# A change to a kernel

A Trainium2 kernel in Tile for eight cores. Each change is traced through the code before it is run; then its result is given, and at the end why.

## The inputs

From the reference program:

~~~python
kernel_name = 'mk_hybrid_d1_jaxref_r8_65bfdd'
~~~

The reference program's inputs, by name, type and shape, before any split over the cores:

~~~text
L0_attn_a_u: bfloat16 [2, 512, 256]
L0_attn_a_W_in: bfloat16 [1288, 256]
L0_attn_a_conv_w: bfloat16 [768, 1, 4]
L0_attn_a_conv_b: bfloat16 [768]
L0_attn_a_dt_bias: bfloat16 [8]
L0_attn_a_A_log: bfloat16 [8]
L0_attn_a_D: bfloat16 [8]
L0_attn_a_norm_w: bfloat16 [512]
L0_attn_a_W_out: bfloat16 [256, 512]
L0_attn_b_Wq: bfloat16 [256, 256]
L0_attn_b_bq: bfloat16 [256]
L0_attn_b_Wk: bfloat16 [256, 256]
L0_attn_b_bk: bfloat16 [256]
L0_attn_b_Wv: bfloat16 [256, 256]
L0_attn_b_bv: bfloat16 [256]
L0_attn_b_Wo: bfloat16 [256, 256]
L0_attn_b_bo: bfloat16 [256]
L0_attn_b_pk: bfloat16 [1, 4, 256]
L0_attn_b_pv: bfloat16 [1, 4, 256]
L0_ffn_Wr: bfloat16 [256, 8]
L0_ffn_br: bfloat16 [8]
L0_ffn_W1: bfloat16 [256, 1024]
L0_ffn_b1: bfloat16 [1024]
L0_ffn_W2: bfloat16 [1024, 256]
L0_ffn_b2: bfloat16 [256]
L0_ffn_A1: bfloat16 [8, 16, 256]
L0_ffn_B1: bfloat16 [8, 1024, 16]
L0_ffn_A2: bfloat16 [8, 16, 1024]
L0_ffn_B2: bfloat16 [8, 256, 16]
~~~

## The kernel

This version passes the check below.

~~~python
import concourse.bass as bass
import concourse.tile as tile
from contextlib import ExitStack
from concourse import mybir
from concourse.kernels.custom_comms.mesh import (
    tile_mesh_allgather_device,
    tile_mesh_alltoall_device,
)
BF = mybir.dt.bfloat16
HF = mybir.dt.float16
F32 = mybir.dt.float32
I32 = mybir.dt.int32
U32 = mybir.dt.uint32
ALU = mybir.AluOpType
ACT = mybir.ActivationFunctionType
AX = mybir.AxisListType
NEG = -1.0e30
NEGA = -30000.0
OFF = {3: 0, 2: 516, 0: 1024, 1: 1156}
MAN_DVE = {mybir.EngineType.PE, mybir.EngineType.Activation, mybir.EngineType.DVE}
GROUPS = [list(range(8))]
def input_shard_spec():
    hp = ("core_a", "core_b")
    return {
        "L0_attn_a_dt_bias": (hp,),
        "L0_attn_a_A_log": (hp,),
        "L0_attn_a_D": (hp,),
    }
def kernel(tc, ins, outs):
    nc = tc.nc
    g = lambda n: ins[n]
    out = outs[0]
    with (
        tc.tile_pool(name="cst", bufs=1) as cst,
        tc.tile_pool(name="wrk", bufs=2) as wrk,
        nc.allow_non_contiguous_dma(reason="small vectors"),
        nc.allow_low_precision(reason="bf16 operands"),
        tc.manual_schedule(engines=MAN_DVE),
    ):
        body(tc, nc, ins, out, cst, wrk)
def body(tc, nc, ins, out, cst, wrk):
    T = lambda shape, dt, name: cst.tile(shape, dt, name=name)
    pools = {}
    stack = ExitStack()
    stack2 = ExitStack()
    def open_psum(**bufs):
        stack.close()
        for n, k in bufs.items():
            pools[n] = stack.enter_context(tc.tile_pool(name="psum_" + n, bufs=k, space=bass.MemoryType.PSUM))
    def PS(shape, dt=F32):
        return pools["one"].tile(shape, dt, name="ps", tag="ps")
    open_psum(one=8)
    early = ExitStack()
    mam = early.enter_context(tc.tile_pool(name="mam", bufs=1))
    TM = lambda shape, dt, name: mam.tile(shape, dt, name=name)
    V, S, G, PE, SY = nc.vector, nc.scalar, nc.gpsimd, nc.tensor, nc.sync
    pid = nc.sync.partition_id()
    hp = pid // 2
    bb = pid % 2
    def ld(shape, src, name, eng=None):
        t = T(shape, BF, name)
        (eng or SY).dma_start(out=t[:], in_=src)
        return t
    u = ins["L0_attn_a_u"]
    W_in = ins["L0_attn_a_W_in"]
    cwd = ins["L0_attn_a_conv_w"]
    cbd = ins["L0_attn_a_conv_b"]
    u_sb = TM([128, 4, 256], BF, "u_sb")
    win = TM([128, 4, 256], BF, "win")
    S.dma_start(out=win[:, 1:3, :], in_=W_in[1024:1280, :].rearrange("(c p) d -> p c d", p=128))
    cw = T([128, 3, 4], BF, "cw")
    S.dma_start(out=cw[:, 1:3, :], in_=cwd[512:768, 0, :].rearrange("(c p) k -> p c k", p=128))
    for jj in range(2):
        SY.dma_start(out=u_sb[:, 2 * jj:2 * jj + 2, :], in_=u[bass.ds(bb, 1), 256 * jj:256 * jj + 256, :].rearrange("b (j p) d -> p (b j) d", p=128))
    SY.dma_start(out=win[:, 0, :], in_=W_in[bass.ds(hp * 128 + 512, 128), :])
    SY.dma_start(out=win[:, 3, :], in_=W_in[bass.ds(hp * 128, 128), :])
    wdt = ld([2, 256], W_in[bass.ds(hp * 2 + 1280, 2), :], "wdt")
    SY.dma_start(out=cw[:, 0, :], in_=cwd[bass.ds(hp * 128, 128), 0, :])
    hv = T([128, 2, 2], BF, "hv")
    SY.dma_start(out=hv[:, 0, :], in_=ins["L0_attn_a_dt_bias"][:].unsqueeze(0).to_broadcast([128, 2]))
    SY.dma_start(out=hv[:, 1, :], in_=ins["L0_attn_a_A_log"][:].unsqueeze(0).to_broadcast([128, 2]))
    cb = T([128, 3], BF, "cb")
    SY.dma_start(out=cb[:, 1:3], in_=cbd[512:768].rearrange("(c p) -> p c", p=128))
    SY.dma_start(out=cb[:, 0:1], in_=cbd[bass.ds(hp * 128, 128)].unsqueeze(1))
    dvec = T([128, 1], BF, "dvec")
    for h in range(2):
        SY.dma_start(out=dvec[64 * h:64 * h + 64, :], in_=ins["L0_attn_a_D"][h:h + 1].unsqueeze(0).to_broadcast([64, 1]))
    wo_n = ld([128, 2, 512], ins["L0_attn_a_W_out"].rearrange("(c p) f -> p c f", p=128), "wo_n")
    nw = ld([128, 4], ins["L0_attn_a_norm_w"].rearrange("(c p) -> p c", p=128), "nw")
    x0 = T([128, 256], BF, "x0")
    SY.dma_start(out=x0[:], in_=u[:, :, :].rearrange("b (j k) d -> (b j) k d", j=4)[:, bass.ds(pid * 16, 16), :])
    wr = ld([128, 2, 8], ins["L0_ffn_Wr"].rearrange("(c p) e -> p c e", p=128), "wr")
    br = ld([1, 8], ins["L0_ffn_br"][:].unsqueeze(0), "br")
    a1n = ld([128, 256], ins["L0_ffn_A1"].rearrange("e r d -> (e r) d"), "a1n")
    b1n = ld([128, 8, 128], ins["L0_ffn_B1"].rearrange("e (p q) r -> p e (q r)", q=8), "b1n")
    a2n = ld([128, 1024], ins["L0_ffn_A2"].rearrange("e r f -> (e r) f"), "a2n")
    b2n = ld([128, 8, 32], ins["L0_ffn_B2"].rearrange("e (p q) r -> p e (q r)", q=2), "b2n")
    w1 = ld([128, 2, 1024], ins["L0_ffn_W1"].rearrange("(c p) f -> p c f", p=128), "w1")
    w2 = ld([128, 8, 256], ins["L0_ffn_W2"].rearrange("(p q) d -> p q d", q=8), "w2")
    b1 = ld([128, 8], ins["L0_ffn_b1"].rearrange("(p q) -> p q", q=8), "b1")
    b2 = ld([1, 256], ins["L0_ffn_b2"][:].unsqueeze(0), "b2")
    wq, wk, wv, wo = [ld([128, 2, 256], ins["L0_attn_b_" + n].rearrange("(c p) f -> p c f", p=128), "w_" + n) for n in ("Wq", "Wk", "Wv", "Wo")]
    bqk = T([128, 3, 2], BF, "bqk")
    for i, n in enumerate(("bq", "bk", "bv")):
        SY.dma_start(out=bqk[:, i, :], in_=ins["L0_attn_b_" + n].rearrange("(c p) -> p c", p=128))
    bo = ld([1, 256], ins["L0_attn_b_bo"][:].unsqueeze(0), "bo")
    pk = ld([4, 256], ins["L0_attn_b_pk"][0], "pk")
    pv = ld([4, 256], ins["L0_attn_b_pv"][0], "pv")
    bvr = ld([4, 256], ins["L0_attn_b_bv"][:].unsqueeze(0).to_broadcast([4, 256]), "bvr")
    ones_f = T([128, 128], F32, "ones_f")
    G.memset(ones_f[:], 1.0)
    id_f = T([128, 128], F32, "id_f")
    G.affine_select(out=id_f[:], in_=ones_f[:], pattern=[[-1, 128]], compare_op=ALU.is_equal, fill=0.0, base=0, channel_multiplier=1)
    zeros = T([128, 512], BF, "zeros")
    V.memset(zeros[:], 0.0)
    pidv = nc.vector.partition_id()
    eps = T([128, 1], F32, "eps")
    V.memset(eps[:], 1e-5)
    inv512 = T([128, 1], BF, "inv512")
    V.memset(inv512[:], 1.0 / 512)
    ident = T([128, 128], BF, "ident")
    V.tensor_copy(out=ident[:], in_=id_f[:])
    identh = T([128, 128], HF, "identh")
    V.tensor_copy(out=identh[:], in_=id_f[:])
    xbc = TM([128, 3, 516], HF, "xbc")
    V.memset(xbc[:, :, 0:3], 0.0)
    ones_b = T([128, 256], BF, "ones_b")
    V.memset(ones_b[:], 1.0)
    tri_f = T([128, 128], F32, "tri_f")
    G.affine_select(out=tri_f[:], in_=ones_f[:], pattern=[[1, 128]], compare_op=ALU.is_ge, fill=0.0, base=0, channel_multiplier=-1)
    mneg = T([128, 128], BF, "mneg")
    G.affine_select(out=mneg[:], in_=zeros[:, 0:128], pattern=[[1, 128]], compare_op=ALU.is_ge, fill=NEG, base=0, channel_multiplier=-1)
    S.preload_act_table_set("natural_log_exp_and_others")
    cdiag = [T([128, 4, 128], BF, f"cdiag{c}") for c in range(3)]
    for c in (1, 2, 0):
        G.tensor_tensor(out=cdiag[c][:], in0=ident[:].unsqueeze(1).to_broadcast([128, 4, 128]), in1=cw[:, c, :].unsqueeze(2).to_broadcast([128, 4, 128]), op=ALU.mult)
    ddiag = T([128, 128], BF, "ddiag")
    G.tensor_scalar(out=ddiag[:], in0=ident[:], scalar1=dvec[:], scalar2=None, op0=ALU.mult)
    def spin(n, w=512):
        d = PS([128, 512])
        for _ in range(n):
            PE.matmul(d[:, 0:w], lhsT=zeros[:, 0:128], rhs=zeros[:, 0:w], start=True, stop=True)
    def rsqrt_eps(out_ap, in_ap, tmp, scale=1.0):
        S.activation(out=tmp, in_=in_ap, func=ACT.Ln, bias=eps[:], scale=scale)
        S.activation(out=out_ap, in_=tmp, func=ACT.Exp, scale=-0.5)
    def tr(out_ps, in_ap):
        idt = identh if in_ap.dtype == HF else ident
        PE.transpose(out=out_ps, in_=in_ap, identity=idt[: in_ap.shape[0], : in_ap.shape[0]])
    spin(10)
    st = T([128, 4, 6], F32, "st1")
    mv = T([128, 4, 2], F32, "mv1")
    for j in range(4):
        V.bn_stats(out=st[:, j, :], in_=u_sb[:, j, :])
    for j in range(4):
        V.bn_aggr(out=mv[:, j, :], in_=st[:, j, :])
    lnv = T([128, 4], F32, "lnv")
    rs1 = T([128, 4], F32, "rs1")
    rsqrt_eps(rs1[:], mv[:, :, 1], lnv[:])
    aexp = T([128, 2], F32, "aexp")
    S.activation(out=aexp[:], in_=hv[:, 1, :], func=ACT.Exp)
    winT = TM([128, 2, 4, 128], BF, "winT")
    pw_ = [PS([128, 4, 128], BF) for _ in range(2)]
    for c in (1, 2, 0, 3):
        for dh in range(2):
            tr(pw_[dh][:, c, :], win[:, c, dh * 128:(dh + 1) * 128])
    wdtT = T([128, 2, 2], BF, "wdtT")
    pwd = PS([128, 2, 2], BF)
    for dh in range(2):
        tr(pwd[:, dh, :], wdt[:, dh * 128:(dh + 1) * 128])
    for dh in range(2):
        S.copy(out=winT[:, dh], in_=pw_[dh][:])
    S.copy(out=wdtT[:], in_=pwd[:])
    spin(3)
    xn = TM([128, 4, 256], HF, "xn")
    xnT = TM([128, 2, 512], HF, "xnT")
    px = [PS([128, 4, 128], HF) for _ in range(2)]
    for j in range(4):
        V.tensor_scalar(out=xn[:, j, :], in0=u_sb[:, j, :], scalar1=mv[:, j, 0:1], scalar2=rs1[:, j:j + 1], op0=ALU.subtract, op1=ALU.mult)
        for dh in range(2):
            tr(px[dh][:, j, :], xn[:, j, dh * 128:(dh + 1) * 128])
    S.copy(out=xnT[:, 0, :], in_=px[0][:].rearrange("p j t -> p (j t)"))
    V.tensor_copy(out=xnT[:, 1, :], in_=px[1][:].rearrange("p j t -> p (j t)"))
    pdt = PS([128, 4, 2])
    for j in range(4):
        for dh in range(2):
            PE.matmul(pdt[:, j, :], lhsT=xnT[:, dh, j * 128:(j + 1) * 128], rhs=wdtT[:, dh, :], start=dh == 0, stop=dh == 1)
    pz = PS([128, 512])
    pp_ = {}
    for c in (1, 2, 0, 3):
        p = pp_[c] = pz if c == 3 else PS([128, 512])
        for dh in range(2):
            PE.matmul(p[:], lhsT=winT[:, dh, c, :], rhs=xnT[:, dh, :], start=dh == 0, stop=dh == 1)
    dtb = T([128, 4, 2], F32, "dtb")
    V.tensor_tensor(out=dtb[:], in0=pdt[:], in1=hv[:, 0, :].unsqueeze(1).to_broadcast([128, 4, 2]), op=ALU.add)
    nabs = T([128, 4, 2], F32, "nabs")
    V.scalar_tensor_tensor(out=nabs[:], in0=dtb[:], scalar=-1.0, in1=dtb[:], op0=ALU.mult, op1=ALU.min)
    e_ = T([128, 4, 2], F32, "e_")
    S.activation(out=e_[:], in_=nabs[:], func=ACT.Exp)
    l_ = T([128, 4, 2], F32, "l_")
    S.activation(out=l_[:], in_=e_[:], func=ACT.Ln, bias=1.0)
    V.tensor_copy(out=xbc[:, 1, 3:515], in_=pp_[1][:])
    S.copy(out=xbc[:, 2, 3:515], in_=pp_[2][:])
    ser = T([128, 4, 2], F32, "ser")
    V.tensor_scalar(out=ser[:], in0=e_[:], scalar1=-0.5, scalar2=1.0, op0=ALU.mult, op1=ALU.add)
    V.tensor_tensor(out=ser[:], in0=ser[:], in1=e_[:], op=ALU.mult)
    V.tensor_tensor(out=l_[:], in0=ser[:], in1=l_[:], op=ALU.max)
    dts = T([128, 4, 2], F32, "dts")
    V.scalar_tensor_tensor(out=dts[:], in0=dtb[:], scalar=0.0, in1=l_[:], op0=ALU.max, op1=ALU.add)
    adt = T([128, 4, 2], F32, "adt")
    V.scalar_tensor_tensor(out=adt[:], in0=dts[:], scalar=-1.0, in1=aexp[:].unsqueeze(1).to_broadcast([128, 4, 2]), op0=ALU.mult, op1=ALU.mult)
    V.tensor_copy(out=xbc[:, 0, 3:515], in_=pp_[0][:])
    act = TM([128, 3, 512], HF, "act")
    def conv(c):
        p = PS([128, 512])
        for k in range(4):
            PE.matmul(p[:], lhsT=cdiag[c][:, k, :], rhs=xbc[:, c, k:k + 512], start=k == 0, stop=k == 3)
        S.activation(out=act[:, c, :], in_=p[:], func=ACT.Silu, bias=cb[:, c:c + 1])
    zs = TM([128, 512], HF, "zs")
    S.activation(out=zs[:], in_=pz[:], func=ACT.Silu)
    conv(1)
    conv(2)
    conv(0)
    pcum = PS([128, 4, 2])
    PE.matmul(pcum[:], lhsT=tri_f[:], rhs=adt[:], start=True, stop=False)
    for i in range(3):
        n = 3 - i
        PE.matmul(pcum[:, i + 1:4, :], lhsT=ones_f[:], rhs=adt[:, i:i + 1, :].to_broadcast([128, n, 2]), start=False, stop=i == 2)
    cum = T([128, 4, 2], F32, "cum")
    V.tensor_copy(out=cum[:], in_=pcum[:])
    ncum = T([128, 4, 2], F32, "ncum")
    V.tensor_scalar(out=ncum[:], in0=cum[:], scalar1=-1.0, scalar2=None, op0=ALU.mult)
    S.preload_act_table_set("natural_log_exp_and_others")
    ee = TM([128, 2, 2560], BF, "ee")
    dd = TM([128, 4, 128], F32, "dd")
    pcs = [PS([128, 4, 128]) for _ in range(2)]
    pc0 = PS([128, 4, 128])
    def offd(h, i):
        S.activation(out=ee[:, h, 512 * i + (i + 1) * 128:512 * i + 512].rearrange("p (j t) -> p j t", t=128), in_=pcs[h][:, i + 1:, :], func=ACT.Exp, bias=ncum[:, i, h:h + 1])
    for dst, h in ((pc0, 0), (pcs[0], 0)):
        for j in range(4):
            PE.transpose(out=dst[:, j, :], in_=cum[:, j, h:h + 1].to_broadcast([128, 128]), identity=id_f[:])
    for i in range(4):
        V.scalar_tensor_tensor(out=dd[:, i, :], in0=pc0[:, i, :], scalar=ncum[:, i, 0:1], in1=mneg[:], op0=ALU.add, op1=ALU.min)
    for i in range(3):
        offd(0, i)
    S.activation(out=ee[:, 0, :].rearrange("p (i x) -> p i x", x=640)[:, :, 0:128], in_=dd[:], func=ACT.Exp)
    pga, pgb, pgc = PS([128, 512]), PS([128, 512]), PS([128, 512])
    pg = [pga[:], pgb[:, 0:384], pgc[:, 0:256], pgb[:, 384:512]]
    for i in range(4):
        PE.matmul(pg[i], lhsT=act[:, 1, i * 128:(i + 1) * 128], rhs=act[:, 2, i * 128:], start=True, stop=True, skip_group_check=True)
    xt = TM([128, 4, 2, 64], BF, "xt")
    p = PS([128, 4, 128], HF)
    for j in range(4):
        tr(p[:, j, :], act[:, 0, j * 128:(j + 1) * 128])
    for j in range(4):
        PE.transpose(out=pcs[1][:, j, :], in_=cum[:, j, 1:2].to_broadcast([128, 128]), identity=id_f[:])
    pcd = PS([128, 4, 128])
    PE.matmul(pcd[:], lhsT=ident[:], rhs=mneg[:].unsqueeze(1).to_broadcast([128, 4, 128]), start=True, stop=False, skip_group_check=True)
    for i in range(4):
        PE.matmul(pcd[:, i, :], lhsT=cum[:, i, 1:2].to_broadcast([128, 128]), rhs=id_f[:], start=False, stop=True, skip_group_check=True)
    for i in range(4):
        if i < 3:
            offd(1, i)
        S.activation(out=ee[:, 1, 640 * i:640 * i + 128], in_=pcd[:, i, :], func=ACT.Exp, bias=ncum[:, i, 1:2])
    V.tensor_tensor(out=xt[:], in0=p[:].rearrange("p j (h q) -> p j h q", h=2), in1=dts[:].unsqueeze(3).to_broadcast([128, 4, 2, 64]), op=ALU.mult)
    woT = T([128, 4, 256], HF, "woT")
    nwf = T([128, 4], F32, "nwf")
    G.tensor_copy(out=nwf[:], in_=nw[:])
    pwo = PS([128, 4, 2, 128], BF)
    for c in range(4):
        for e in range(2):
            tr(pwo[:, c, e, :], wo_n[:, e, c * 128:(c + 1) * 128])
    for c in range(4):
        S.activation(out=woT[:, c, :], in_=pwo[:, c].rearrange("p e t -> p (e t)"), func=ACT.Copy, scale=nwf[:, c:c + 1])
    mt = TM([128, 2, 4, 512], BF, "mt")
    py = PS([128, 512])
    PE.matmul(py[:], lhsT=ddiag[:], rhs=act[:, 0, :], start=True, stop=False, skip_group_check=True)
    for h in range(2):
        for i in range(4):
            V.tensor_tensor(out=mt[:, h, i, i * 128:], in0=pg[i], in1=ee[:, h, i * 640:i * 512 + 512], op=ALU.mult)
            PE.matmul(py[64 * h:64 * h + 64, i * 128:], lhsT=xt[:, i, h, :], rhs=mt[:, h, i, i * 128:], start=False, stop=i == 3, skip_group_check=True)
    yg = T([128, 8, 64], HF, "yg")
    V.tensor_tensor(
        out=yg[:].rearrange("p r (j i) -> p j r i", j=4),
        in0=py[:].rearrange("p (j r i) -> p j r i", j=4, r=8),
        in1=zs[:].rearrange("p (j r i) -> p j r i", j=4, r=8),
        op=ALU.mult)
    yr = T([128, 8, 64], HF, "yr")
    tile_mesh_alltoall_device(tc, yr[:], yg[:], replica_groups=GROUPS)
    early.close()
    att = stack2.enter_context(tc.tile_pool(name="att", bufs=1))
    TA = lambda shape, dt, name: att.tile(shape, dt, name=name)
    b1q = T([128, 8, 128], BF, "b1q")
    G.tensor_copy(out=b1q[:].rearrange("p q (e r) -> p e q r", e=8), in_=b1n[:].rearrange("p e (q r) -> p e q r", q=8))
    b2q = T([128, 2, 128], BF, "b2q")
    G.tensor_copy(out=b2q[:].rearrange("p q (e r) -> p e q r", e=8), in_=b2n[:].rearrange("p e (q r) -> p e q r", q=2))
    a1T = T([128, 2, 128], BF, "a1T")
    b2T = T([128, 256], BF, "b2T")
    pkT = T([128, 2, 4], BF, "pkT")
    p = PS([128, 5, 128], BF)
    for dh in range(2):
        tr(p[:, dh, :], a1n[:, dh * 128:(dh + 1) * 128])
        tr(p[:, 2 + dh, :], b2q[:, dh, :])
        tr(p[:, 4, dh * 4:dh * 4 + 4], pk[:, dh * 128:(dh + 1) * 128])
    S.copy(out=a1T[:], in_=p[:, 0:2, :])
    S.activation(out=b2T[:].rearrange("p (d q) -> p q d", q=2), in_=p[:, 2:4, :], func=ACT.Copy, scale=2.0)
    S.copy(out=pkT[:], in_=p[:, 4, 0:8].rearrange("p (a b) -> p a b", a=2))
    a2T = T([128, 8, 128], BF, "a2T")
    b1T = T([128, 8, 128], BF, "b1T")
    p = PS([128, 8, 128], BF)
    for k in range(8):
        tr(p[:, k, :], b1q[:, k, :])
    S.activation(out=b1T[:], in_=p[:], func=ACT.Copy, scale=2.0)
    p = PS([128, 8, 128], BF)
    for k in range(8):
        tr(p[:, k, :], a2n[:].rearrange("p (f q) -> p q f", q=8)[:, k, :])
    S.copy(out=a2T[:], in_=p[:])
    w1v = w1[:].rearrange("p c (f q) -> p c q f", q=8)
    vpre = T([4, 256], HF, "vpre")
    G.tensor_tensor(out=vpre[:], in0=pv[:], in1=bvr[:], op=ALU.subtract)
    sq = T([128, 8, 64], BF, "sq")
    V.tensor_tensor(out=sq[:], in0=yr[:], in1=yr[:], op=ALU.mult)
    bm = T([128, 8], BF, "bm")
    bm0 = T([128, 8], BF, "bm0")
    G.affine_select(out=bm0[:], in_=ones_b[:, 0:8], pattern=[[-16, 8]], compare_op=ALU.is_ge, fill=0.0, base=0, channel_multiplier=1)
    G.affine_select(out=bm[:], in_=bm0[:], pattern=[[16, 8]], compare_op=ALU.is_ge, fill=0.0, base=15, channel_multiplier=-1)
    sel = T([128, 16], BF, "sel")
    V.tensor_reduce(out=sel[:], in_=ident[:].rearrange("p (h i) -> p i h", i=16), op=ALU.add, axis=AX.X)
    rp_i = T([128, 1], I32, "rp_i")
    G.iota(rp_i[:], pattern=[[0, 1]], base=0, channel_multiplier=1)
    rp_a = T([128, 1], I32, "rp_a")
    V.tensor_scalar(out=rp_a[:], in0=rp_i[:], scalar1=15, scalar2=None, op0=ALU.bitwise_and)
    rowp = T([128, 1], F32, "rowp")
    V.tensor_copy(out=rowp[:], in_=rp_a[:])
    xio = T([128, 240], F32, "xio")
    G.iota(xio[:], pattern=[[1, 240]], base=-112, channel_multiplier=0, allow_small_or_imprecise_dtypes=True)
    big = T([128, 240], BF, "big")
    V.tensor_scalar(out=big[:], in0=xio[:], scalar1=rowp[:], scalar2=NEGA, op0=ALU.is_gt, op1=ALU.mult)
    maskr = T([128, 128], BF, "maskr")
    V.tensor_copy(out=maskr[:], in_=big[:, bass.ds(112 - 16 * pidv, 128)])
    io8 = T([128, 8, 16], BF, "io8")
    G.iota(io8[:], pattern=[[1, 8], [0, 16]], base=0, channel_multiplier=0, allow_small_or_imprecise_dtypes=True)
    okt = T([128, 8], F32, "okt")
    G.iota(okt[:], pattern=[[16, 8]], base=0, channel_multiplier=0, allow_small_or_imprecise_dtypes=True)
    okb = T([128, 8], F32, "okb")
    V.tensor_scalar(out=okb[:], in0=okt[:], scalar1=rowp[:], scalar2=59.5, op0=ALU.add, op1=ALU.is_lt)
    okr = T([128, 1], F32, "okr")
    V.tensor_copy(out=okr[:], in_=okb[:, bass.ds(pidv, 1)])
    i8 = T([128, 8, 8], F32, "i8")
    G.iota(i8[:], pattern=[[0, 8], [1, 8]], base=0, channel_multiplier=0, allow_small_or_imprecise_dtypes=True)
    kW = T([128, 2, 4], F32, "kW")
    for j in range(4):
        G.memset(kW[:, :, j], (128 * (j + 1) + 4) / 2 - 59.5)
    kM = T([128, 2, 4], F32, "kM")
    for j in range(4):
        G.memset(kM[:, :, j], (128 * (j + 1) + 4) / (1 if j < 2 else 2) - 63)
    bmh = T([128, 4, 8, 16], HF, "bmh")
    G.tensor_copy(out=bmh[:], in_=bm[:].unsqueeze(1).unsqueeze(3).to_broadcast([128, 4, 8, 16]))
    hb = [T([128, 2, 8], F32, f"hb{x}") for x in range(2)]
    for x in range(2):
        G.memset(hb[x][:, 0], -1.0e30)
        G.memset(hb[x][:, 1], 1.0e30)
    pss = PS([128, 1])
    po = PS([128, 256])
    sqv = sq[:].rearrange("p (c b) t -> p c (b t)", b=2)
    yrv = yr[:].rearrange("p (c b) t -> p c (b t)", b=2)
    for c in range(4):
        PE.matmul(po[:], lhsT=yrv[:, c], rhs=woT[:, c, :], start=c == 0, stop=c == 3)
    for c in range(4):
        PE.matmul(pss[:], lhsT=sqv[:, c], rhs=inv512[:], start=c == 0, stop=c == 3)
    spin(6)
    lns = T([128, 1], F32, "lns")
    rs2 = T([128, 1], F32, "rs2")
    rsqrt_eps(rs2[:], pss[:], lns[:])
    x1 = T([128, 256], F32, "x1")
    V.scalar_tensor_tensor(out=x1[:], in0=po[:], scalar=rs2[:], in1=x0[:], op0=ALU.mult, op1=ALU.add)
    def layernorm_T(x, tag, n):
        st = T([128, 6], F32, "st" + tag)
        mv = T([128, 2], F32, "mv" + tag)
        V.bn_stats(out=st[:], in_=x[:])
        V.bn_aggr(out=mv[:], in_=st[:])
        lv = T([128, 1], F32, "lv" + tag)
        rs = T([128, 1], F32, "rs" + tag)
        rsqrt_eps(rs[:], mv[:, 1:2], lv[:])
        xn = T([128, 256], HF, "xn" + tag)
        V.tensor_scalar(out=xn[:], in0=x[:], scalar1=mv[:, 0:1], scalar2=rs[:], op0=ALU.subtract, op1=ALU.mult)
        spin(n)
        p = PS([128, 2, 128], HF)
        for dh in range(2):
            tr(p[:, dh, :], xn[:, dh * 128:(dh + 1) * 128])
        xT = T([128, 2, 128], HF, "xT" + tag)
        V.tensor_copy(out=xT[:], in_=p[:])
        return xT
    def ffn(x, tag):
        xT = layernorm_T(x, tag, 6 if tag == "a" else 4)
        pl = PS([128, 8])
        PE.matmul(pl[:], lhsT=ones_b[0:1, 0:128], rhs=br[:], start=True, stop=False)
        for dh in range(2):
            PE.matmul(pl[:], lhsT=xT[:, dh, :], rhs=wr[:, dh, :], start=False, stop=dh == 1)
        top = T([128, 8], F32, "top" + tag)
        V.max(out=top[:], in_=pl[:])
        nm = T([128, 1], F32, "nm" + tag)
        V.tensor_scalar(out=nm[:], in0=top[:, 0:1], scalar1=-1.0, scalar2=None, op0=ALU.mult)
        idx = T([128, 8], U32, "idx" + tag)
        V.max_index(out=idx[:], in_max=top[:], in_values=pl[:])
        idf = T([128, 2], F32, "idf" + tag)
        V.tensor_copy(out=idf[:], in_=idx[:, 0:2])
        oh = T([128, 2, 128], BF, "oh" + tag)
        for k in range(2):
            V.tensor_scalar(out=oh[:, k, :], in0=io8[:].rearrange("p e r -> p (e r)"), scalar1=idf[:, k:k + 1], scalar2=None, op0=ALU.is_equal)
        et = T([128, 8], F32, "et" + tag)
        se = T([128, 1], F32, "se" + tag)
        S.activation(out=et[:], in_=top[:], func=ACT.Exp, bias=nm[:], accum_out=se[:])
        rse = T([128, 1], F32, "rse" + tag)
        V.reciprocal(out=rse[:], in_=se[:])
        w = T([128, 2], HF, "w" + tag)
        V.tensor_scalar(out=w[:], in0=et[:, 0:2], scalar1=rse[:], scalar2=None, op0=ALU.mult)
        pt1 = PS([128, 128])
        for dh in range(2):
            PE.matmul(pt1[:], lhsT=a1T[:, dh, :], rhs=xT[:, dh, :], start=dh == 0, stop=dh == 1)
        pt1s = T([128, 128], HF, "pt1s" + tag)
        S.copy(out=pt1s[:], in_=pt1[:])
        phs = []
        pmw = PS([128, 2, 128])
        for q in range(8):
            if q == 5:
                for k in range(2):
                    PE.matmul(pmw[:, k, :], lhsT=oh[:, k, :], rhs=ident[:], start=k == 0, stop=True, skip_group_check=True)
            if q % 2 == 0:
                pq = PS([128, 2, 2, 128])
            phs.append(pq[:, q % 2])
            for dh in range(2):
                PE.matmul(phs[q], lhsT=w1v[:, dh, q, :], rhs=xT[:, dh, :].unsqueeze(1).to_broadcast([128, 2, 128]), start=(dh == 0 and q % 2 == 0), stop=False, skip_group_check=True)
        pwb = PS([128, 2, 128])
        for k in range(2):
            PE.matmul(pwb[:, k, :], lhsT=w[:, k:k + 1].to_broadcast([128, 128]), rhs=ident[:], start=k == 0, stop=True, skip_group_check=True)
        t1m = T([128, 2, 128], HF, "t1m" + tag)
        V.tensor_tensor(out=t1m[:], in0=pmw[:], in1=pt1s[:].unsqueeze(1).to_broadcast([128, 2, 128]), op=ALU.mult)
        wb = T([128, 2, 2, 128], HF, "wb" + tag)
        V.tensor_copy(out=wb[:], in_=pwb[:].unsqueeze(1).to_broadcast([128, 2, 2, 128]))
        mk = T([128, 2, 128], BF, "mk" + tag)
        V.tensor_copy(out=mk[:], in_=pmw[:])
        for q in range(8):
            PE.matmul(phs[q], lhsT=b1T[:, q, :], rhs=t1m[:], start=False, stop=True, skip_group_check=True)
        pt2 = PS([128, 2, 128])
        pout = PS([128, 256])
        for k in range(2):
            PE.matmul(pout[:], lhsT=wb[0:1, 0, k, :], rhs=b2[:], start=k == 0, stop=False)
        for q0, n in ((0, 2), (2, 2), (4, 2), (6, 1), (7, 1)):
            a = wrk.tile([128, 2, 2, 128], HF, name="a", bufs=4)
            aw = wrk.tile([128, 2, 2, 128], HF, name="aw", bufs=4)
            am = wrk.tile([128, 2, 128], HF, name="am", bufs=4)
            for i in range(n):
                S.activation(out=a[:, i], in_=phs[q0 + i], func=ACT.Gelu_apprx_tanh, bias=b1[:, q0 + i:q0 + i + 1])
            V.tensor_tensor(out=aw[:, 0:n], in0=a[:, 0:n], in1=wb[:, 0:n], op=ALU.mult)
            V.tensor_tensor(out=am[:, 0:n], in0=aw[:, 0:n, 0, :], in1=aw[:, 0:n, 1, :], op=ALU.add)
            for i in range(n):
                PE.matmul(pt2[:], lhsT=a2T[:, q0 + i, :], rhs=aw[:, i], start=q0 + i == 0, stop=q0 + i == 7)
            for i in range(n):
                PE.matmul(pout[:], lhsT=am[:, i], rhs=w2[:, q0 + i, :], start=False, stop=False)
        S.preload_act_table_set("natural_log_exp_and_others")
        t2m = T([128, 2, 128], HF, "t2m" + tag)
        for k in range(2):
            V.tensor_tensor(out=t2m[:, k], in0=pt2[:, k], in1=mk[:, k], op=ALU.mult)
            PE.matmul(pout[:], lhsT=t2m[:, k, :], rhs=b2T[:], start=False, stop=k == 1)
        return pout
    pf = ffn(x1, "a")
    x2 = T([128, 256], F32, "x2")
    V.tensor_tensor(out=x2[:], in0=pf[:], in1=x1[:], op=ALU.add)
    xT2 = layernorm_T(x2, "b", 5)
    xall = T([128, 8, 256], HF, "xall")
    tile_mesh_allgather_device(tc, xall[:], xT2[:].rearrange("p c t -> p (c t)"), "R p f -> S p R f", replica_groups=GROUPS)
    xv = xall[:].rearrange("p r (c b j i) -> p c b j r i", c=2, b=2, j=4)
    xr = T([128, 2, 2, 516], HF, "xr")
    G.memset(xr[:, :, :, 512:516], 0.0)
    xz = T([128, 2, 2, 128], HF, "xz")
    G.memset(xz[:], 0.0)
    sel4 = T([4, 128], HF, "sel4")
    G.memset(sel4[:], 0.0)
    G.tensor_copy(out=sel4[:, 124:128], in_=identh[0:4, 0:4])
    qbd = []
    for hg in range(2):
        p = PS([128, 128])
        for dh in range(2):
            PE.matmul(p[:], lhsT=wq[:, dh, hg * 128:(hg + 1) * 128], rhs=xT2[:, dh, :], start=dh == 0, stop=dh == 1)
        qt = T([128, 128], HF, f"qt{hg}")
        V.tensor_scalar(out=qt[:], in0=p[:], scalar1=bqk[:, 0, hg:hg + 1], scalar2=0.25, op0=ALU.add, op1=ALU.mult)
        qb = T([128, 8, 8, 16], HF, f"qbd{hg}")
        (V, G)[hg].tensor_tensor(out=qb[:], in0=qt[:].rearrange("p (s i) -> p s i", i=16).unsqueeze(2).to_broadcast([128, 8, 8, 16]), in1=bmh[:, 0].unsqueeze(1).to_broadcast([128, 8, 8, 16]), op=ALU.mult)
        qbd.append(qb)
    spin(5)
    kT = {}
    for hg in range(2):
        for b in range(2):
            k = T([128, 516], HF, f"kT{b}{hg}")
            V.tensor_copy(out=k[:, 512:516], in_=pkT[:, hg, :])
            kT[b, hg] = k
    open_psum(big=2, tp=2)
    for b in range(2):
        for c in range(2):
            G.tensor_copy(out=xr[:, c, b, 0:512].rearrange("p (j r i) -> p j r i", j=4, r=8), in_=xv[:, c, b])
    G.tensor_copy(out=xz[:, :, :, 0:4], in_=xr[:, :, :, 0:4])
    def keys(hg, b):
        p = pools["tp"].tile([128, 512], F32, name="kp", tag="tp")
        for dh in range(2):
            PE.matmul(p[:], lhsT=wk[:, dh, hg * 128:(hg + 1) * 128], rhs=xv[:, dh, b], start=dh == 0, stop=dh == 1)
        if hg == 0:
            V.tensor_scalar(out=kT[b, hg][:, 0:256], in0=p[:, 0:256], scalar1=bqk[:, 1, hg:hg + 1], scalar2=None, op0=ALU.add)
            S.activation(out=kT[b, hg][:, 256:512], in_=p[:, 256:512], func=ACT.Identity, bias=bqk[:, 1, hg:hg + 1])
        else:
            S.activation(out=kT[b, hg][:, 0:512], in_=p[:], func=ACT.Identity, bias=bqk[:, 1, hg:hg + 1])
    vv = {}
    def values(b):
        p = PO()
        for j in range(4):
            for dh in range(2):
                PE.matmul(p[:, j * 256:(j + 1) * 256], lhsT=xr[:, dh, b, j * 128 + 4:(j + 1) * 128 + 4], rhs=wv[:, dh, :], start=dh == 0 and j % 2 == 0, stop=dh == 1, skip_group_check=True)
        PE.matmul(p[:, 768:1024], lhsT=sel4[:], rhs=vpre[:], start=False, stop=True, skip_group_check=True)
        v = T([128, 4, 256], HF, f"v{b}")
        S.copy(out=v[:], in_=p[:, 0:1024].rearrange("p (j f) -> p j f", j=4))
        for j in range(4):
            vv[b, j] = v[:, j, :]
    def values0():
        p = PO()
        for b in range(2):
            for dh in range(2):
                PE.matmul(p[:, b * 256:(b + 1) * 256], lhsT=xz[:, dh, b, :], rhs=wv[:, dh, :], start=dh == 0 and b == 0, stop=dh == 1, skip_group_check=True)
        v = T([128, 2, 256], HF, "vz")
        S.copy(out=v[:], in_=p[:, 0:512].rearrange("p (b f) -> p b f", b=2))
        for b in range(2):
            vv[b, -1] = v[:, b, :]
    oT = T([128, 2, 128], HF, "oT")
    BIG = lambda: pools["big"].tile([128, 1536], F32, name="big", tag="big")
    PO = lambda: pools["po"].tile([128, 1024], F32, name="po", tag="po")
    lts = [TA([128, 1536], HF, f"lts{k}") for k in range(4)]
    TP = lambda: pools["tp"].tile([128, 5, 128], HF, name="tp", tag="tp")
    GR = [(hg, b) for hg in range(2) for b in range(2)]
    sh = [TA([128, 1536], HF, f"sh{k}") for k in range(4)]
    ex = [TA([128, 1536], F32, f"ex{k}") for k in range(4)]
    W_ = [128 * (j + 1) + 4 for j in range(4)]
    g8 = [T([128, 8, 8, 8], F32, f"g8{x}") for x in range(2)]
    nm_ = [T([128, 4], F32, f"nm_{k}") for k in range(4)]
    t_ = [T([128, 8], F32, f"t_{x}") for x in range(2)]
    gp = [T([128, 8], F32, f"gp{x}") for x in range(2)]
    big_ps = [None] * 4
    sm = lambda name, dt=F32: wrk.tile([128, 8], dt, name=name, bufs=4)
    def scores(k):
        hg, b = GR[k]
        big_ps[k] = p = BIG()
        key = kT[b, hg]
        for j in (3, 2, 0, 1):
            o, W = OFF[j], W_[j]
            lhs = qbd[hg][:, b * 4 + j, :, :].rearrange("p h i -> p (h i)")
            w0 = min(W, 512)
            m0 = 128 * j + 4
            PE.matmul(p[:, o:o + w0], lhsT=lhs, rhs=key[:, 0:w0], start=True, stop=False, skip_group_check=True)
            PE.matmul(p[:, o + m0:o + w0], lhsT=ident[:], rhs=maskr[:, 0:w0 - m0], start=False, stop=True, skip_group_check=True)
            if W > 512:
                PE.matmul(p[:, 512:516], lhsT=lhs, rhs=key[:, 512:516], start=True, stop=False, skip_group_check=True)
                PE.matmul(p[:, 512:516], lhsT=ident[:], rhs=maskr[:, 124:128], start=False, stop=True, skip_group_check=True)
        S.copy(out=sh[k][:, 0:904], in_=p[:, 0:904])
        S.copy(out=sh[k][:, 1024:1416], in_=p[:, 1024:1416])
    def group(k):
        x, b = GR[k]
        for j in (3, 2, 0, 1):
            for q in range(8):
                lo, n = OFF[j] + q, W_[j] // 8 + (1 if q < W_[j] % 8 else 0)
                V.max(out=g8[x][:, b * 4 + j, q, :], in_=sh[k][:, bass.DynSlice(lo, n, step=8)])
                yield
        mx = wrk.tile([128, 4], F32, name="mx", bufs=2)
        V.tensor_reduce(out=mx[:], in_=g8[x][:, b * 4:b * 4 + 4, :, 0], op=ALU.max, axis=AX.X)
        yield
        V.tensor_scalar(out=nm_[k][:], in0=mx[:], scalar1=-1.0, scalar2=None, op0=ALU.mult)
        yield
    def expo(k):
        for j in (3, 2, 0, 1):
            S.activation(out=ex[k][:, OFF[j]:OFF[j] + W_[j]], in_=big_ps[k][:, OFF[j]:OFF[j] + W_[j]], func=ACT.Exp, bias=nm_[k][:, j:j + 1])
    def init(x):
        s6, s8 = sm("s6"), sm("s8")
        V.tensor_reduce(out=s8[:], in_=g8[x][:, :, :, 7], op=ALU.add, axis=AX.X)
        yield
        V.tensor_reduce(out=s6[:], in_=g8[x][:, :, :, 5], op=ALU.add, axis=AX.X)
        yield
        V.tensor_scalar(out=t_[x][:], in0=s8[:], scalar1=0.125 * 1.00003, scalar2=None, op0=ALU.mult)
        yield
        V.tensor_tensor(out=s6[:], in0=s6[:], in1=s8[:], op=ALU.subtract)
        yield
        V.tensor_scalar(out=gp[x][:], in0=s6[:], scalar1=0.75 / 128, scalar2=1e-9, op0=ALU.mult, op1=ALU.max)
        yield
    def cnt_act(x, c, lo=0, hi=8):
        for q in range(lo, hi):
            b, j = q // 4, q % 4
            k = x * 2 + b
            if True:
                S.activation(out=wrk.tile([128, 516], BF, name="ja", bufs=3)[:, 0:W_[j]], in_=sh[k][:, OFF[j]:OFF[j] + W_[j]], func=ACT.Sign, scale=-1.0, bias=t_[x][:, b * 4 + j:b * 4 + j + 1], accum_out=c[:, b * 4 + j:b * 4 + j + 1])
    def cnt_dve(x, c, lo=0, lt=False):
        for q in range(lo, 8):
            b, j = q // 4, q % 4
            k = x * 2 + b
            if True:
                o = (lts[k][:, OFF[j]:OFF[j] + W_[j]] if lt else wrk.tile([128, 516], HF, name="jv", bufs=3)[:, 0:W_[j]])
                V.tensor_scalar(out=o, in0=sh[k][:, OFF[j]:OFF[j] + W_[j]], scalar1=t_[x][:, b * 4 + j:b * 4 + j + 1], scalar2=None, op0=ALU.is_lt if lt else ALU.is_ge, op1=ALU.add, accum_out=c[:, b * 4 + j:b * 4 + j + 1])
                yield
    def upd(x, kc, first=False):
        n, c = kc
        t = t_[x]
        u = sm("u")
        kw2 = kW[:].rearrange("p b j -> p (b j)")
        for lo, hi, kd in ((0, n, "a"), (n, 8, "v")):
            if lo == hi:
                continue
            if kd == "a":
                V.scalar_tensor_tensor(out=u[:, lo:hi], in0=c[:, lo:hi], scalar=-0.5, in1=kw2[:, lo:hi], op0=ALU.mult, op1=ALU.add)
            else:
                V.tensor_scalar(out=u[:, lo:hi], in0=c[:, lo:hi], scalar1=-59.5, scalar2=None, op0=ALU.add)
            yield
        ht = sm("ht")
        V.tensor_scalar(out=ht[:], in0=t[:], scalar1=0.5, scalar2=None, op0=ALU.mult)
        yield
        ud = wrk.tile([128, 2, 8], I32, name="ud", bufs=4)
        bad = sm("bad", I32)
        V.tensor_scalar(out=ud[:, 0], in0=u[:], scalar1=0.0, scalar2=None, op0=ALU.is_gt)
        yield
        V.tensor_scalar(out=ud[:, 1], in0=u[:], scalar1=0.0, scalar2=None, op0=ALU.is_le)
        yield
        st = sm("st")
        V.tensor_tensor(out=st[:], in0=u[:], in1=gp[x][:], op=ALU.mult)
        yield
        u2 = sm("u2")
        V.tensor_tensor(out=u2[:], in0=u[:], in1=u[:], op=ALU.mult)
        yield
        V.copy_predicated(hb[x][:], ud[:], ht[:].unsqueeze(1).to_broadcast([128, 2, 8]))
        yield
        tn = sm("tn")
        V.tensor_tensor(out=tn[:], in0=st[:], in1=t[:], op=ALU.add)
        yield
        V.tensor_scalar(out=bad[:], in0=u2[:], scalar1=14.0, scalar2=None, op0=ALU.is_gt)
        yield
        if not first:
            ab = wrk.tile([128, 2, 8], F32, name="ab", bufs=4)
            V.tensor_tensor(out=ab[:], in0=hb[x][:], in1=ht[:].unsqueeze(1).to_broadcast([128, 2, 8]), op=ALU.add)
            yield
            V.tensor_tensor(out=tn[:], in0=tn[:], in1=ab[:, 1], op=ALU.min)
            yield
            V.tensor_tensor(out=tn[:], in0=tn[:], in1=ab[:, 0], op=ALU.max)
            yield
        V.copy_predicated(t[:], bad[:], tn[:])
        yield
    def last_act(x, c):
        for j in (3, 2):
            for b in range(2):
                k = x * 2 + b
                sl = slice(OFF[j], OFF[j] + W_[j])
                S.activation(out=lts[k][:, sl], in_=sh[k][:, sl], func=ACT.Sign, scale=-1.0, bias=t_[x][:, b * 4 + j:b * 4 + j + 1], accum_out=c[:, b * 4 + j:b * 4 + j + 1])
    def last_dve(x, c):
        for j in (1, 0):
            for b in range(2):
                k = x * 2 + b
                sl = slice(OFF[j], OFF[j] + W_[j])
                V.tensor_scalar(out=lts[k][:, sl], in0=sh[k][:, sl], scalar1=t_[x][:, b * 4 + j:b * 4 + j + 1], scalar2=None, op0=ALU.is_lt, op1=ALU.add, accum_out=c[:, b * 4 + j:b * 4 + j + 1])
                yield
    r8 = [T([128, 8, 8], F32, f"r8{x}") for x in range(2)]
    eth = [T([128, 8], F32, f"eth{x}") for x in range(2)]
    gd = T([128, 2, 8], BF, "gd")
    def last8(x):
        rr = {}
        for j in (3, 2):
            for b in range(2):
                k = x * 2 + b
                rr[b, j] = wrk.tile([128, 516], F32, name="r", bufs=6)
                sl = slice(OFF[j], OFF[j] + W_[j])
                G.tensor_tensor(out=rr[b, j][:, 0:W_[j]], in0=lts[k][:, sl], in1=ex[k][:, sl], op=ALU.mult)
        for j in (1, 0):
            for b in range(2):
                k = x * 2 + b
                r_ = wrk.tile([128, 260], F32, name="rs", bufs=2)
                sl = slice(OFF[j], OFF[j] + W_[j])
                V.tensor_tensor(out=r_[:, 0:W_[j]], in0=lts[k][:, sl], in1=ex[k][:, sl], op=ALU.mult)
                yield
                V.max(out=r8[x][:, b * 4 + j, :], in_=r_[:, 0:W_[j]])
                yield
        for j in (3, 2):
            for b in range(2):
                V.max(out=r8[x][:, b * 4 + j, :], in_=rr[b, j][:, 0:W_[j]])
                yield
    def kth(x, c):
        want = sm("want")
        wv_, cv_ = [a_[:].rearrange("p (b j) -> p b j", b=2) for a_ in (want, c)]
        V.tensor_tensor(out=wv_[:, :, 0:2], in0=cv_[:, :, 0:2], in1=kM[:, :, 0:2], op=ALU.subtract)
        yield
        V.scalar_tensor_tensor(out=wv_[:, :, 2:4], in0=cv_[:, :, 2:4], scalar=0.5, in1=kM[:, :, 2:4], op0=ALU.mult, op1=ALU.subtract)
        yield
        oh8 = wrk.tile([128, 8, 8], F32, name="oh8", bufs=2)
        V.tensor_tensor(out=oh8[:], in0=i8[:], in1=want[:].unsqueeze(2).to_broadcast([128, 8, 8]), op=ALU.is_equal)
        yield
        hit = sm("hit")
        V.tensor_reduce(out=hit[:], in_=oh8[:], op=ALU.add, axis=AX.X)
        yield
        V.tensor_tensor(out=oh8[:], in0=oh8[:], in1=r8[x][:], op=ALU.mult)
        yield
        for b in range(2):
            V.tensor_tensor(out=hit[:, b * 4:b * 4 + 1], in0=hit[:, b * 4:b * 4 + 1], in1=okr[:], op=ALU.max)
            yield
        V.tensor_reduce(out=eth[x][:], in_=oh8[:], op=ALU.add, axis=AX.X)
        yield
        V.tensor_scalar(out=gd[:, x, :], in0=hit[:], scalar1=-1.0, scalar2=1.0, op0=ALU.mult, op1=ALU.add)
        yield
    dens = [T([128, 4], F32, f"dens{k}") for k in range(4)]
    prs = sh
    rdms = [None] * 4
    def probs(k, js=(3, 2, 1, 0)):
        x, b = GR[k]
        for j in js:
            sl = slice(OFF[j], OFF[j] + W_[j])
            V.scalar_tensor_tensor(out=prs[k][:, sl], in0=ex[k][:, sl], scalar=eth[x][:, b * 4 + j:b * 4 + j + 1], in1=ex[k][:, sl], op0=ALU.is_ge, op1=ALU.mult, accum_out=dens[k][:, j:j + 1])
            yield
    def norm(k):
        rd = wrk.tile([128, 4], F32, name="rd", bufs=2)
        V.reciprocal(out=rd[:], in_=dens[k][:])
        rdms[k] = wrk.tile([128, 4, 128], F32, name="rdm", bufs=3)
        G.tensor_tensor(out=rdms[k][:], in0=bmh[:].rearrange("p j h d -> p j (h d)"), in1=rd[:].unsqueeze(2).to_broadcast([128, 4, 128]), op=ALU.mult)
    ptt, pos = {}, {}
    def tpose(k, j):
        ta = TP()
        for c in range(-1, j + 1):
            lo = OFF[j] + (0 if c < 0 else c * 128 + 4)
            tr(ta[:, c + 1, :], prs[k][:, lo:lo + 128])
        ptt[k, j] = pt = wrk.tile([128, 5, 128], HF, name="pta", bufs=4)
        S.copy(out=pt[:, 0:j + 2, :], in_=ta[:, 0:j + 2, :])
    def pvt(k, j):
        hg, b = GR[k]
        if j == 3:
            pos[k] = PO()
        o = pos[k][:, j * 128:(j + 1) * 128]
        for c in range(-1, j + 1):
            PE.matmul(o, lhsT=ptt[k, j][:, c + 1, :], rhs=vv[b, c][:, hg * 128:(hg + 1) * 128], start=c == -1, stop=c == j)
    omd = {}
    def pv_om(k):
        omd[k] = om = wrk.tile([128, 4, 128], HF, name="om", bufs=2)
        for j0 in (2, 0):
            V.tensor_tensor(out=om[:, j0:j0 + 2], in0=pos[k][:, j0 * 128:(j0 + 2) * 128].rearrange("p (j d) -> p j d", j=2), in1=rdms[k][:, j0:j0 + 2], op=ALU.mult)
        for j in range(4):
            PE.matmul(pos[k][:, 512 + j * 16:512 + (j + 1) * 16], lhsT=om[:, j, :], rhs=sel[:], start=True, stop=True)
    def pv_out(k):
        hg, b = GR[k]
        V.tensor_scalar(out=oT[:, hg, b * 64:(b + 1) * 64], in0=pos[k][:, 512:576], scalar1=bqk[:, 2, hg:hg + 1], scalar2=None, op0=ALU.add)
    def fallback(x):
        pf = PO()
        PE.matmul(pf[0:1, 0:8], lhsT=ones_b[:, 0:1], rhs=gd[:, x, :], start=True, stop=True)
        fl = T([1, 9], I32, f"fl{x}")
        V.tensor_reduce(out=fl[:, 8:9], in_=pf[0:1, 0:8], op=ALU.add, axis=AX.X)
        V.tensor_copy(out=fl[:, 0:8], in_=pf[0:1, 0:8])
        nbad = nc.values_load(fl[0:1, 8:9], min_val=0, max_val=4096)
        with tc.If(nbad > 0):
            for b in range(2):
                k = x * 2 + b
                for j in range(4):
                    q = b * 4 + j
                    tbad = nc.values_load(fl[0:1, q:q + 1], min_val=0, max_val=4096)
                    with tc.If(tbad > 0):
                        W = W_[j]
                        src = ex[k][:, OFF[j]:OFF[j] + W]
                        w8 = wrk.tile([128, 516], F32, name="r", bufs=6)
                        m8 = sm("m8")
                        for n in range(8):
                            V.max(out=m8[:], in_=src if n == 0 else w8[:, 0:W])
                            if n < 7:
                                V.match_replace(out=w8[:, 0:W], in_to_replace=m8[:], in_values=src if n == 0 else w8[:, 0:W], imm_value=-1.0)
                        V.tensor_copy(out=eth[x][:, q:q + 1], in_=m8[:, 7:8])
    def run(*gens):
        live = list(gens)
        while live:
            for g_ in list(live):
                if next(g_, run) is run:
                    live.remove(g_)
    def take(g_, n):
        for _ in range(n):
            next(g_, None)
    def warm(src, n):
        d = PO()
        for _ in range(n):
            PE.matmul(d[:, 0:512], lhsT=zeros[:, 0:128], rhs=src, start=True, stop=True)
    def spin_tp(n):
        d = pools["tp"].tile([128, 512], F32, name="kp", tag="tp")
        for _ in range(n):
            PE.matmul(d[:], lhsT=zeros[:, 0:128], rhs=zeros[:], start=True, stop=True)
    keys(0, 0)
    keys(0, 1)
    scores(0)
    keys(1, 0)
    scores(1)
    keys(1, 1)
    spin_tp(12)
    run(group(0))
    expo(0)
    scores(2)
    spin_tp(8)
    run(group(1))
    run(init(0))
    expo(1)
    n1 = sm("ca")
    cnt_act(0, n1, 0, 2)
    scores(3)
    cnt_act(0, n1, 2, 8)
    run(group(2))
    expo(2)
    g3 = group(3)
    take(g3, 26)
    run(g3, upd(0, (8, n1), first=True))
    n2 = sm("cb")
    cnt_act(0, n2, 0, 4)
    run(cnt_dve(0, n2, 4), init(1))
    m1 = sm("cc")
    expo(3)
    cnt_act(1, m1, 0, 4)
    run(upd(0, (4, n2)), cnt_dve(1, m1, 4))
    open_psum(po=2, tp=4)
    n3, m2 = sm("cd"), sm("ce")
    cnt_act(0, n3, 0, 1)
    run(upd(1, (4, m1), first=True), cnt_dve(0, n3, 1))
    cnt_act(1, m2, 0, 6)
    run(upd(0, (1, n3)))
    n4 = sm("cf")
    cnt_act(0, n4, 0, 4)
    run(cnt_dve(0, n4, 4), cnt_dve(1, m2, 6))
    run(upd(0, (4, n4)), upd(1, (6, m2)))
    m3 = sm("cg")
    n5 = sm("ch")
    last_act(0, n5)
    cnt_act(1, m3, 0, 5)
    run(last_dve(0, n5), cnt_dve(1, m3, 5))
    values(0)
    values(1)
    values0()
    run(last8(0))
    run(kth(0, n5), upd(1, (5, m3)))
    m4 = sm("ci")
    cnt_act(1, m4, 0, 8)
    fallback(0)
    run(probs(0))
    norm(0)
    for j in (3, 2, 1, 0):
        tpose(0, j)
    run(probs(1))
    norm(1)
    for j in (3, 2, 1, 0):
        tpose(1, j)
        pvt(0, j)
    run(upd(1, (8, m4)))
    m5 = sm("cj")
    last_act(1, m5)
    for j in (3, 2, 1, 0):
        pvt(1, j)
    run(last_dve(1, m5))
    l8 = last8(1)
    take(l8, 8)
    pv_om(0)
    pv_om(1)
    pv_out(0)
    pv_out(1)
    warm(lts[2][:, 0:512], 8)
    run(l8)
    run(kth(1, m5))
    fallback(1)
    warm(zeros[:], 5)
    lag = []
    for k in (2, 3):
        for j in (3, 2, 1, 0):
            run(probs(k, (j,)))
            tpose(k, j)
            lag.append((k, j))
            if len(lag) > 2:
                pvt(*lag.pop(0))
        norm(k)
    for kj in lag:
        pvt(*kj)
    pv_om(2)
    pv_om(3)
    pv_out(2)
    pv_out(3)
    open_psum(one=8)
    pa = PS([128, 256])
    for hg in range(2):
        PE.matmul(pa[:], lhsT=oT[:, hg, :], rhs=wo[:, hg, :], start=hg == 0, stop=False)
    PE.matmul(pa[:], lhsT=ones_b[0:1, 0:128], rhs=bo[:], start=False, stop=True)
    x3 = T([128, 256], F32, "x3")
    V.tensor_tensor(out=x3[:], in0=pa[:], in1=x2[:], op=ALU.add)
    pf = ffn(x3, "c")
    x4 = T([128, 256], BF, "x4")
    V.tensor_tensor(out=x4[:], in0=pf[:], in1=x3[:], op=ALU.add)
    oall = T([128, 8, 256], BF, "oall")
    tile_mesh_allgather_device(tc, oall[:], x4[:], "R p f -> S p R f", replica_groups=GROUPS)
    ov = out[:, :, :].rearrange("b (j r i) d -> b j i r d", j=4, r=8)
    for b in range(2):
        for j in range(4):
            q = b * 4 + j
            eng = SY if q % 2 == 0 else S
            eng.dma_start(out=ov[b, j], in_=oall[16 * q:16 * q + 16, :, :])
    stack.close()
    stack2.close()
~~~

## The check

Each version is built for the chip and then run in the instruction-level simulator with its race detector on. The run must end, and the outputs must be finite and agree with the reference within bounds. A version can fail by a data race, a semaphore race, a deadlock, NaN or inf, wrong values, a read of memory that it has not written, or a refusal by the build. The simulator fills memory that was never written with NaN and refuses most reads of bytes that still belong to an earlier tile. Tile gives a tile its slot at its first write; tiles of one tag take their slots in the order in which the code first writes them, while other ready work may be reordered; a deadlock over slots is found when the kernel is built.

## Change 1, to the kernel above

~~~diff
--- before.py
+++ after.py
@@ -777,9 +777,9 @@
         for _ in range(n):
             next(g_, None)
     def warm(src, n):
-        d = PO()
+        d = pools["tp"].tile([128, 320], F32, name="wp", tag="tp")
         for _ in range(n):
-            PE.matmul(d[:, 0:512], lhsT=zeros[:, 0:128], rhs=src, start=True, stop=True)
+            PE.matmul(d[:], lhsT=zeros[:, 0:128], rhs=src[:, 0:320], start=True, stop=True)
     def spin_tp(n):
         d = pools["tp"].tile([128, 512], F32, name="kp", tag="tp")
         for _ in range(n):
@@ -811,19 +811,19 @@
     cnt_act(0, n2, 0, 4)
     run(cnt_dve(0, n2, 4), init(1))
     m1 = sm("cc")
+    cnt_act(1, m1, 0, 3)
+    run(upd(0, (4, n2)), cnt_dve(1, m1, 3))
     expo(3)
-    cnt_act(1, m1, 0, 4)
-    run(upd(0, (4, n2)), cnt_dve(1, m1, 4))
     open_psum(po=2, tp=4)
     n3, m2 = sm("cd"), sm("ce")
-    cnt_act(0, n3, 0, 1)
-    run(upd(1, (4, m1), first=True), cnt_dve(0, n3, 1))
+    cnt_act(0, n3, 0, 2)
+    run(upd(1, (3, m1), first=True), cnt_dve(0, n3, 2))
     cnt_act(1, m2, 0, 6)
-    run(upd(0, (1, n3)))
+    run(upd(0, (2, n3)), cnt_dve(1, m2, 6))
     n4 = sm("cf")
-    cnt_act(0, n4, 0, 4)
-    run(cnt_dve(0, n4, 4), cnt_dve(1, m2, 6))
-    run(upd(0, (4, n4)), upd(1, (6, m2)))
+    cnt_act(0, n4, 0, 2)
+    run(cnt_dve(0, n4, 2))
+    run(upd(0, (2, n4)), upd(1, (6, m2)))
     m3 = sm("cg")
     n5 = sm("ch")
     last_act(0, n5)
@@ -854,15 +854,16 @@
     run(last_dve(1, m5))
     l8 = last8(1)
     take(l8, 8)
+    warm(lts[2][:, 0:320], 13)
     pv_om(0)
     pv_om(1)
+    warm(zeros[:], 10)
+    run(l8)
     pv_out(0)
     pv_out(1)
-    warm(lts[2][:, 0:512], 8)
-    run(l8)
     run(kth(1, m5))
     fallback(1)
-    warm(zeros[:], 5)
+    warm(zeros[:], 6)
     lag = []
     for k in (2, 3):
         for j in (3, 2, 1, 0):
~~~

### Trace

1. The hunks, in order.
 - `warm`: the scratch tile moves from `PO()` to `pools["tp"].tile([128, 320], F32, name="wp", tag="tp")`, and the matmul takes 320 columns of `src`.
 - Threshold search: `expo(3)` moves behind the `m1` counts and `upd(0, (4, n2))`. The ACT/DVE splits become 3 for `m1`, 2 for `n3` and 2 for `n4`, and `cnt_dve(1, m2, 6)` runs one round earlier.
 - Tail: a `warm` of 13 on `lts[2]` goes before `pv_om(0)`, a `warm` of 10 on `zeros` follows `pv_om(1)`, `run(l8)` moves ahead of both `pv_out` calls, and the last `warm` grows from 5 to 6.

2. Scratch shape and operands. 320 fp32 columns are 1280 bytes. The Trainium skill's PSUM page limits a matmul output to one 2 KiB bank, so the output fits. `TP()` is `[128, 5, 128]` fp16, also 1280 bytes, and PSUM tiles are padded to a bank. `open_psum(po=2, tp=4)` gives 2 × 4096 bytes (4 banks) plus 4 banks, 8 in all, so no growth. The operands are `zeros[:, 0:128]` bf16 [128,128] against 320 columns of fp16 `lts[2]` or bf16 `zeros`, both in SBUF, 128 partitions each. `zeros[:]` has 512 columns, and `lts[2][:, 0:320]` sliced again by 0:320 stays in bounds. TensorE writes PSUM, which is its legal target.

3. Does the tag `tp` exist whenever `warm` is called? All three calls come after `open_psum(po=2, tp=4)` and before the final `open_psum(one=8)`. The 2048-byte `kp` tiles of `keys` and `spin_tp` belong to the earlier pool. Closed.

4. Is `lts[2]` written before the first `warm`? `GR[2]` is (1, 0). `last_act(1, m5)` begins with j=3, b=0, so k = 2, with `sl = slice(0, 516)`: columns 0 to 515 are written by ACT under that name. `warm` reads 0 to 319 afterwards in code order, and Tile puts the wait between ACT and PE. No later line writes that range; `last_dve` writes j=1 at 1156 and j=0 at 1024. The GpSimd products only read it. Closed.

5. `tp` slots. With 4 slots, `tpose(0, 3..0)` uses 0,1,2,3 and `tpose(1, 3..0)` uses 0,1,2,3, each released by `S.copy(out=pt[:, 0:j + 2, :], ...)` and the transposes before it. The first `warm` takes slot 0, the second slot 1, the third slot 2, and `tpose(2, 3)` slot 3. Can the first `warm` wait for ever? Its slot needs the copy of `tpose(1, 3)`, which stands before `last_act(1, m5)` on ACT; that copy needs PE transposes that stand earlier. The copy also needs a `pta` slot (4 buffers): `tpose(1, 3)` needs that of `tpose(0, 3)`, freed by `pvt(0, 3)`. In the loop `tpose(1, 3)` precedes `pvt(0, 3)` on PE, but the transposes themselves need no `pta`; the copy waits on ACT while PE goes on to `pvt(0, 3)`. `tpose(1, 2)`, `tpose(1, 1)` and `tpose(1, 0)` use tp slots 1, 2, 3, freed by the copies of `tpose(0, 2)`, `tpose(0, 1)` and `tpose(0, 0)`, not by the blocked ones. So the chain moves. The scratch tiles have no reader, and PE's own last matmul ends them.

6. `po` slots with `warm` gone from that tag: `values(0)` 0, `values(1)` 1, `values0` 0, `pf` of `fallback(0)` 1, `pos[0]` 0, `pos[1]` 1, `pf` of `fallback(1)` 0, `pos[2]` 1, `pos[3]` 0. `pf` of `fallback(1)` needs `pv_out(0)`, `pos[2]` needs `pv_out(1)`; both are on DVE before `kth(1, m5)`. `pos[3]` needs the reads into `fl`. In each case the release precedes the new write in code order. No cycle.

7. The tail on DVE. `take(l8, 8)` consumes two yields for each of four tiles (j = 1, 0 by b = 0, 1), that is 8, and the four GpSimd products are emitted at the first `next`. Then come the `pv_om` multiplies, the four remaining `V.max`, the two `pv_out`. Could the `V.max` wait on something behind `pv_out`? They need GpSimd products of `lts[2]`, `lts[3]`, `ex[2]`, `ex[3]`, none produced from `oT`. `pv_om` needs `rdms` from `norm(0)` and `norm(1)`, emitted earlier. The `r` order is unchanged: 4 tiles in `last8(0)`, `w8` in `fallback(0)`, 4 in `last8(1)`. `pv_out` still reads columns 512 to 575 after the `sel` matmuls, and `pos` still holds them. `kth(1, m5)` follows `run(l8)`, so `r8[1]` is complete.

8. The `expo(3)` move. It reads `big_ps[3]` and `nm_[3]`; `nm_[3]` comes from `g3`, drained in `run(g3, upd(0, (8, n1), first=True))`. The move keeps it before `open_psum(po=2, tp=4)`, so the `big` tile is still open, and new tiles there wait on its release. `ex[3]` is first needed in `last8(1)`, far later. Closed.

9. The count splits, by hand. `m1`: ACT q = 0,1,2, DVE q = 3..7, consumed by `upd(1, (3, m1), first=True)`: u[0:3] by the sign formula, u[3:8] by minus 59.5. `n3`: ACT 0,1, DVE 2..7, `upd(0, (2, n3))`. `m2`: ACT 0..5, DVE 6,7, `upd(1, (6, m2))`. `n4`: ACT 0,1, DVE 2..7, `upd(0, (2, n4))`. Every column of each 8-wide tile is written once before it is read, and each split equals its `upd` argument. The tags `cb` to `cf` are distinct, so no slot is shared.

10. Does any count see a threshold from the wrong round? `n2` counts end before `upd(0, (4, n2))`; `n3` counts start after it. `m1` counts use `t_[1]` of `init(1)`, finished in `run(cnt_dve(0, n2, 4), init(1))`. `m2` counts start after `upd(1, (3, m1))`. The interleaved `run(upd(0, (2, n3)), cnt_dve(1, m2, 6))` changes `t_[0]` but reads `t_[1]` and `sh[3]` (q = 6, 7 give b = 1), so the streams are disjoint. `n4` starts after it. `upd(1, (6, m2))` writes `t_[1]` after all `m2` readers, with Tile's WAR wait against ACT.

11. Do the two formulas mean the same? ACT sums Sign(t − s) = less − greater, and −0.5 times this plus W/2 − 59.5 gives greater − 59.5. DVE gives count(s ≥ t) − 59.5. They differ only by half per exact tie. A row that misses its final window shows in `hit`, and `fallback` recomputes `eth` exactly; only the j=0 rows that `okr` marks are counted as hit whatever their window. The number of rounds is unchanged.

12. Forecast. No step found an unmet wait, an unwritten byte, or a mismatched count. The riskiest new access is the first `warm` reading `lts[2]` and taking a `tp` slot ahead of `pv_om`; `last_act(1, m5)` and the `S.copy` in `tpose` close it. The version is expected to pass.

Verdict before the run: it passes the check (chance of passing: 93 in 100).

### Result

The version passed the check.

## Why change 1 passed

A near version deadlocked:

~~~text
concourse.bass_interp.DeadlockException: Deadlock detected!
Tile po_1879 (needed by I-1880, InstMatmult from kernel.py::782) is waiting for a slot of tag 'po' (without tag= or offset=, a tile's tag is its name) of pool 'psum_po' (bufs=2); all of that tag's slots are held by po_1781, po_1840.
If the tiles on a line above must be live at the same time, raise bufs= for their tag or give some of them another tag.
Core 0, ins I-1881, InstMatmult from kernel.py::782 deadlocked waiting for instruction I-1880, InstMatmult from kernel.py::782 to start in instruction I-1881
[cut]
~~~

From that version to this one:

~~~diff
--- before.py
+++ after.py
@@ -778,7 +778,7 @@
             next(g_, None)
     def warm(src, n):
-        d = PO()
+        d = pools["tp"].tile([128, 320], F32, name="wp", tag="tp")
         for _ in range(n):
-            PE.matmul(d[:, 0:512], lhsT=zeros[:, 0:128], rhs=src, start=True, stop=True)
+            PE.matmul(d[:], lhsT=zeros[:, 0:128], rhs=src[:, 0:320], start=True, stop=True)
     def spin_tp(n):
         d = pools["tp"].tile([128, 512], F32, name="kp", tag="tp")
@@ -855,8 +855,8 @@
     l8 = last8(1)
     take(l8, 8)
-    warm(lts[2][:, 0:512], 8)
+    warm(lts[2][:, 0:320], 13)
     pv_om(0)
     pv_om(1)
-    warm(zeros[:], 5)
+    warm(zeros[:], 10)
     run(l8)
     pv_out(0)
@@ -864,5 +864,5 @@
     run(kth(1, m5))
     fallback(1)
-    warm(zeros[:], 5)
+    warm(zeros[:], 6)
     lag = []
     for k in (2, 3):
~~~

The riskiest place is the first `warm(lts[2][:, 0:320], 13)`, which now stands between the last `pvt(1, j)` and `pv_om(0)`. At that point `pos[0]` and `pos[1]` both hold live results, since `pv_om` and `pv_out` still have to read them, and `po` has only two buffers.

The line that keeps it right is `d = pools["tp"].tile([128, 320], F32, name="wp", tag="tp")`. In the pool opened by `open_psum(po=2, tp=4)`, the only `tp` tiles with a reader are those of `tpose`, and `S.copy(out=pt[:, 0:j + 2, :], ...)` is that reader. The slot this `warm` takes needs only the copy of `tpose(1, 3)`, which depends on nothing behind the `warm`.

The near version kept `d = PO()`. Its message says `po_1879`, needed by an InstMatmult, waits for a slot of tag 'po' (bufs=2) held by `po_1781` and `po_1840`. The message does not give their names in the code, but tiles of one tag are first written in code order, and `pos[0]` and `pos[1]` are the last two `PO()` tiles before the first `warm`, so they are the holders. Their release comes after `pv_out(0)` and `pv_out(1)`, while the `sel` matmuls of `pv_om` queue on PE behind the waiting `warm`, so neither side can move.

In the passing kernel before the change, `warm` also used `PO()`, but both of its calls followed `pv_out(0)` and `pv_out(1)`, which protected them. The slot rule comes from the message and the stated Tile behaviour.

On a chip. No chip run of this version is shown, and a pass in the simulator leaves that open.

The trace in hindsight. The forecast was right. Step 5 decided it: the `warm` tile sits in `tp`, whose earlier holders are freed by ACT copies already ahead of it. Step 6 recounted `po` without `warm` and found no cycle, but did not say that a `PO()` tile at the new place would have found both slots held by `pos[0]` and `pos[1]`; so the reason for the retagging is missing.

Slots recounted: `tpose(0, ...)` 0 to 3, `tpose(1, ...)` 0 to 3, then `warm` 0, 1, 2 and `tpose(2, 3)` 3, as stated. The splits 3, 2, 6, 2 match their `upd` arguments. The result settles the slot doubts in steps 5 and 6 and, for the simulator, the reordered counts in steps 9 and 10.

To carry over. When a scratch matmul moves ahead of the last readers of live PSUM tiles, count the slots of its tag at the new place and check that each holder's release does not depend on PE work queued behind the scratch matmul.
